# A change to a kernel

A Trainium2 kernel in Tile. Each change is traced through the code before it is run; then its result is given, and at the end why.

## The inputs

From the reference program:

~~~python
kernel_name = 'mk_gnn_ffn_d4_gnn_r16_d9afd5'
~~~

The reference program's inputs, by name, type and shape:

~~~text
x: float32 [625, 512]
src: int32 [20000]
dst: int32 [20000]
edge_type_32: int32 [20000]
edge_weight: float32 [20000]
edge_weight1: float32 [20000, 1]
L0_gnn_weight: float32 [8, 512, 512]
L0_gnn_bias: float32 [512]
L0_ffn_Wg: float32 [512, 16]
L0_ffn_bg: float32 [16]
L0_ffn_We: float32 [16, 512, 512]
L0_ffn_be: float32 [16, 512]
L1_gnn_W_conv: float32 [512, 128]
L1_gnn_b_conv: float32 [128]
L1_gnn_W_lin: float32 [128, 512]
L1_gnn_b_lin: float32 [512]
L1_ffn_gate_weight: float32 [1, 512, 8]
L1_ffn_experts: float32 [8, 512, 512]
L2_gnn_bases: float32 [8, 512, 512]
L2_gnn_w_comp: float32 [32, 8]
L2_gnn_h_bias: float32 [512]
L2_ffn_W_ih: float32 [4, 2048, 512]
L2_ffn_W_hh: float32 [4, 2048, 512]
L2_ffn_b_ih: float32 [4, 2048]
L2_ffn_b_hh: float32 [4, 2048]
L2_ffn_W_sel: float32 [4, 1536]
L2_ffn_b_sel: float32 [4]
L3_gnn_W1: float32 [512, 1024]
L3_gnn_att_src1: float32 [4, 256]
L3_gnn_att_dst1: float32 [4, 256]
L3_gnn_b1: float32 [1024]
L3_gnn_W2: float32 [1024, 1024]
L3_gnn_att_src2: float32 [4, 256]
L3_gnn_att_dst2: float32 [4, 256]
L3_gnn_b2: float32 [1024]
L3_gnn_fcW: float32 [1024, 512]
L3_gnn_fcb: float32 [512]
L3_ffn_r_w1: float32 [512, 128]
L3_ffn_r_b1: float32 [128]
L3_ffn_r_w2: float32 [128, 3]
L3_ffn_r_b2: float32 [3]
L3_ffn_wq0: float32 [512, 512]
L3_ffn_wk0: float32 [512, 512]
L3_ffn_wv0: float32 [512, 512]
L3_ffn_wo0: float32 [512, 512]
L3_ffn_wq1: float32 [512, 512]
L3_ffn_wk1: float32 [512, 256]
L3_ffn_wv1: float32 [512, 256]
L3_ffn_wo1: float32 [512, 512]
L3_ffn_wq2: float32 [512, 512]
L3_ffn_wk2: float32 [512, 64]
L3_ffn_wv2: float32 [512, 64]
L3_ffn_wo2: float32 [512, 512]
~~~

## The kernel

This version passes the check below. Parts that the changes do not touch are left out, as marked.

~~~python
from contextlib import ExitStack
import concourse.bass as bass
import concourse.tile as tile
from concourse import mybir
from concourse._compat import with_exitstack
from concourse.masks import make_identity
F32 = mybir.dt.float32
F16 = mybir.dt.float16
BF16 = mybir.dt.bfloat16
I32 = mybir.dt.int32
U32 = mybir.dt.uint32
AF = mybir.ActivationFunctionType
ALU = mybir.AluOpType
AX = mybir.AxisListType
PSUM = bass.MemoryType.PSUM
DRAM = bass.MemoryType.DRAM
N = 625
D = 512
E = 20000
P = 125
NT = N // P
DC = D // 128
EC = E // P
SPLIT = ((0, 512), (512, N))
class _Kernel:
    def __init__(self, tc, a, out):
        self.tc, self.nc, self.a, self.out = tc, tc.nc, a, out
    def row_bcast(self, ap, n, parts=P):
        return bass.AP(tensor=ap.tensor, offset=ap.offset, ap=[[0, parts], [1, n]])
    def layer_norm(self, pool):
        nc, x = self.nc, self.x
        st = pool.tile([P, NT, 6], F32, name="ln_st")
        mv = pool.tile([P, NT, 2], F32, name="ln_mv")
        rs = pool.tile([P, NT], F32, name="ln_rs")
        xn = pool.tile([P, NT, D], F32, name="ln_x")
# ... lines 36 to 46 left out
    def transpose_nodes(self, src, dst, psum):
        nc = self.nc
        for t in range(NT):
            ps = psum.tile([128, DC, P], F32, name="tr_ps")
            for c in range(DC):
                nc.tensor.transpose(ps[:, c, :], src[:, t, c * 128 : (c + 1) * 128], self.ident[:P, :P])
            nc.vector.tensor_copy(dst[:, :, t * P : (t + 1) * P], ps)
    def setup(self, ctx):
        tc, nc, a = self.tc, self.nc, self.a
        const = self.const = ctx.enter_context(tc.tile_pool(name="const", bufs=1))
        self.dram = ctx.enter_context(tc.tile_pool(name="dram", bufs=1, space=DRAM))
        self.x = const.tile([P, NT, D], F32, name="x")
        nc.sync.dma_start(self.x, a["x"].rearrange("(t p) c -> p t c", p=P))
        self.ident = const.tile([128, 128], F32, name="ident")
        make_identity(nc, self.ident)
        self.eps = const.tile([P, 1], F32, name="eps")
        nc.vector.memset(self.eps, 1e-5)
        self.ones = const.tile([128, 128], F32, name="ones")
        nc.vector.memset(self.ones, 1.0)
        self.iota = const.tile([P, N], F16, name="iota")
        nc.gpsimd.iota(self.iota, pattern=[[1, N]], base=0, channel_multiplier=0,
                       allow_small_or_imprecise_dtypes=True)
        self.node = const.tile([P, NT], F32, name="node")
# ... lines 70 to 72 left out
    def graph(self):
        tc, nc, a, const = self.tc, self.nc, self.a, self.const
        def edges(name, key, dtype):
            e = const.tile([P, EC], dtype, name=name)
            nc.sync.dma_start(e, a[key].rearrange("(p c) -> p c", p=P))
            return e
# ... lines 79 to 83 left out
        self.src = const.tile([P, EC], F32, name="src_f")
        self.dst = const.tile([P, EC], F32, name="dst_f")
        nc.vector.tensor_copy(self.src, self.src_i)
        nc.vector.tensor_copy(self.dst, dst_i)
        self.count = const.tile([P, NT, N], F32, name="count")
        self.deg_w = const.tile([P, NT], F32, name="deg_w")
        with tc.tile_pool(name="graph", bufs=1) as pool, tc.tile_pool(
            name="onehot", bufs=4
        ) as oh, tc.tile_pool(name="graph_ps", bufs=1, space=PSUM) as psum:
            w3 = pool.tile([P, EC, 3], BF16, name="w3")
            rest = pool.tile([P, EC], F32, name="w_rest")
# ... lines 95 to 99 left out
            R = N - 512
            main = [psum.tile([P, 512], F32, name=f"cnt{t}") for t in range(NT)]
            side = [psum.tile([P, 512], F32, name=f"cnt_side{i}") for i in range(2)]
# ... lines 103 to 106 left out
            for c in range(EC):
                s1 = oh.tile([P, N], BF16, name="src_1h")
                d1 = oh.tile([P, N], BF16, name="dst_1h")
# ... lines 110 to 123 left out
    def gather_sum(self, table, width, index, weight, finish):
        tc, nc = self.tc, self.nc
        with tc.tile_pool(name="gather", bufs=6) as gp, tc.tile_pool(
            name="wonehot", bufs=4
        ) as oh, tc.tile_pool(name="gather_ps", bufs=1, space=PSUM) as psum:
            acc = [psum.tile([P, 512], F32, name=f"acc{t}") for t in range(NT)]
            for c in range(EC):
                m = gp.tile([P, width], F32, name="msg")
                nc.gpsimd.indirect_dma_start(
                    out=m, out_offset=None, in_=table,
                    in_offset=bass.IndirectOffsetOnAxis(ap=index[:, c : c + 1], axis=0),
                )
                w1 = oh.tile([P, N], F32, name="dst_w")
                nc.vector.tensor_scalar(w1, self.iota, self.dst[:, c : c + 1], weight[:, c : c + 1],
                                        op0=ALU.is_equal, op1=ALU.mult)
                for t in range(NT):
                    nc.tensor.matmul(acc[t][:, :width], w1[:, t * P : (t + 1) * P], m,
                                     start=c == 0, stop=c == EC - 1)
            for t in range(NT):
                finish(t, acc[t][:, :width])
    def bias_row(self, pool, key, name="bias"):
        b = pool.tile([P, D], F32, name=name)
        self.nc.sync.dma_start(b, self.row_bcast(self.a[key], D))
        return b
    def inv_sqrt(self, pool, deg, name):
        nc = self.nc
        shape = list(deg.shape)
        r = pool.tile(shape, F32, name=name)
        pos = pool.tile(shape, F32, name=name + "_pos")
        nc.vector.tensor_scalar(r, deg, 1e-30, None, op0=ALU.max)
        nc.scalar.activation(r, r, AF.Sqrt)
        nc.vector.reciprocal(r, r)
        nc.vector.tensor_scalar(pos, deg, 0.0, None, op0=ALU.is_gt)
        nc.vector.tensor_mul(r, r, pos)
        return r
    def store(self):
        self.nc.sync.dma_start(self.out.rearrange("(t p) c -> p t c", p=P), self.x)
    def l0_gnn(self):
        tc, nc, a, x = self.tc, self.nc, self.a, self.x
        K = 8
        with ExitStack() as ctx:
            pool = ctx.enter_context(tc.tile_pool(name="ch", bufs=1))
            wp = ctx.enter_context(tc.tile_pool(name="ch_w", bufs=2))
            tp = ctx.enter_context(tc.tile_pool(name="ch_t", bufs=3))
            xn = self.layer_norm(pool)
            bias = self.bias_row(pool, "L0_gnn_bias")
            lap = pool.tile([P, NT, N], F32, name="lap")
            with tc.tile_pool(name="ch_deg", bufs=1) as dp, tc.tile_pool(
                name="ch_deg_ps", bufs=1, space=PSUM
            ) as psum:
                col = psum.tile([P, NT], F32, name="deg_col")
                row = psum.tile([P, 1024], F32, name="deg_row")
# ... lines 176 to 191 left out
            psum = ctx.enter_context(tc.tile_pool(name="ch_ps", bufs=1, space=PSUM))
            acc = [psum.tile([P, D], F32, name=f"ch_acc{t}") for t in range(NT)]
            prev, cur = None, xn
            for k in range(K):
                w = wp.tile([128, DC, D], F32, name="ch_wk")
                nc.sync.dma_start(w, a["L0_gnn_weight"][k].rearrange("(c p) o -> p c o", p=128))
                if k:
                    nxt = tp.tile([P, NT, D], F32, name="ch_x")
                    for t in range(NT):
                        ps = psum.tile([P, D], F32, name="ch_l", bufs=2)
# ... lines 202 to 211 left out
                xT = wp.tile([128, DC, N], F32, name="ch_xT")
                for t in range(NT):
                    ps = psum.tile([128, DC, P], F32, name="ch_tr")
# ... lines 215 to 225 left out
    def l0_ffn(self):
        tc, nc, a, x = self.tc, self.nc, self.a, self.x
        NE = 16
        with tc.tile_pool(name="sw", bufs=1) as pool, tc.tile_pool(
            name="sw_ps", bufs=2, space=PSUM
        ) as psum, tc.tile_pool(name="sw_ps1", bufs=1, space=PSUM) as ps1:
            wg = pool.tile([128, DC, NE], F32, name="wg")
            nc.sync.dma_start(wg, a["L0_ffn_Wg"].rearrange("(c p) e -> p c e", p=128))
            bg = pool.tile([1, NE], F32, name="bg")
            nc.sync.dma_start(bg, a["L0_ffn_bg"].rearrange("(o e) -> o e", o=1))
            xn = self.layer_norm(pool)
            mean = pool.tile([128, DC], F32, name="mean")
            pm = ps1.tile([128, DC], F32, name="mean_ps")
# ... lines 239 to 243 left out
            pl = ps1.tile([1, NE], F32, name="gate_ps")
            for c in range(DC):
                nc.tensor.matmul(pl, mean[:, c : c + 1], wg[:, c, :], start=c == 0, stop=c == DC - 1)
            sc = pool.tile([1, NE], F32, name="scores")
            st = pool.tile([1, 4], F32, name="sm")
# ... lines 249 to 253 left out
            mx = pool.tile([1, 8], F32, name="mx")
            ix = pool.tile([1, 8], U32, name="ix")
            nc.vector.max_with_indices(mx, ix, sc)
            e = nc.sync.value_load(ix[0:1, 0:1], min_val=0, max_val=NE - 1)
            w = pool.tile([128, DC, D], F32, name="we")
# ... lines 259 to 261 left out
            b = pool.tile([1, D], F32, name="be")
            nc.sync.dma_start(b, a["L0_ffn_be"][bass.ds(e, 1), :])
            pg = ps1.tile([P, 1], F32, name="gate_col")
            nc.tensor.matmul(pg, self.ones[:1, :P], mx[:, 0:1], start=True, stop=True)
            gate = pool.tile([P, 1], F32, name="gate")
            nc.vector.tensor_copy(gate, pg)
            xT = pool.tile([128, DC, N], F32, name="xT")
            self.transpose_nodes(xn, xT, psum)
            for t in range(NT):
                ps = psum.tile([P, D], F32, name="y_ps")
# ... lines 272 to 277 left out
    def l1_gnn(self):
        tc, nc, a, x = self.tc, self.nc, self.a, self.x
        H = 128
        with tc.tile_pool(name="gc", bufs=1) as pool:
            wc = pool.tile([128, DC, H], F32, name="wc")
            nc.sync.dma_start(wc, a["L1_gnn_W_conv"].rearrange("(c p) h -> p c h", p=128))
            wl = pool.tile([H, D], F32, name="wl")
            nc.sync.dma_start(wl, a["L1_gnn_W_lin"])
            bc = pool.tile([P, H], F32, name="bc")
            nc.sync.dma_start(bc, self.row_bcast(a["L1_gnn_b_conv"], H))
            bias = self.bias_row(pool, "L1_gnn_b_lin")
            table = self.dram.tile([N, H], F32, name="conv_table")
            xn = self.layer_norm(pool)
            deg = pool.tile([P, NT], F32, name="deg")
            nc.vector.tensor_scalar_add(deg, self.deg_w, 1.0)
            dinv = self.inv_sqrt(pool, deg, "dinv")
            h = pool.tile([P, NT, H], F32, name="h")
            agg = pool.tile([P, NT, H], F32, name="agg")
            with tc.tile_pool(name="gc_ps", bufs=2, space=PSUM) as psum:
                xT = pool.tile([128, DC, N], F32, name="xT")
                self.transpose_nodes(xn, xT, psum)
                for t in range(NT):
                    ps = psum.tile([P, H], F32, name="h_ps")
# ... lines 301 to 304 left out
            nc.sync.dma_start(table.rearrange("(t p) h -> p t h", p=P), h)
            def finish(t, ps):
                nc.vector.tensor_add(agg[:, t, :], ps, h[:, t, :])
                nc.vector.scalar_tensor_tensor(agg[:, t, :], agg[:, t, :], dinv[:, t : t + 1], bc,
                                               op0=ALU.mult, op1=ALU.add)
            self.gather_sum(table, H, self.src_i, self.ew, finish)
            with tc.tile_pool(name="gc_ps2", bufs=2, space=PSUM) as psum, tc.tile_pool(
                name="gc2", bufs=2
            ) as p2:
                for t in range(NT):
                    pt = psum.tile([H, P], F32, name="aggT_ps")
                    nc.tensor.transpose(pt, agg[:, t, :], self.ident[:P, :P])
                    aT = p2.tile([H, P], F32, name="aggT")
                    nc.scalar.copy(aT, pt)
                    ps = psum.tile([P, D], F32, name="lin_ps")
# ... lines 320 to 322 left out
    def l1_ffn(self):
        tc, nc, a, x = self.tc, self.nc, self.a, self.x
        NE, ITERS = 8, 8
        M = N // NE
        with ExitStack() as ctx:
            pool = ctx.enter_context(tc.tile_pool(name="ec", bufs=1))
            p2 = ctx.enter_context(tc.tile_pool(name="ec2", bufs=2))
            psum = ctx.enter_context(tc.tile_pool(name="ec_ps", bufs=2, space=PSUM))
            gw = pool.tile([128, DC, NE], F32, name="gw")
            nc.sync.dma_start(gw, a["L1_ffn_gate_weight"].rearrange("h (c p) e -> p (h c) e", p=128))
            xn = self.layer_norm(pool)
            xT = pool.tile([128, DC, N], F32, name="xT")
            self.transpose_nodes(xn, xT, psum)
            g = pool.tile([P, NT, NE], F32, name="gates")
            for t in range(NT):
                ps = psum.tile([P, NE], F32, name="small_ps")
# ... lines 339 to 342 left out
            for _ in range(ITERS):
                ps = psum.tile([P, NE], F32, name="small_ps")
                for t in range(NT):
                    nc.tensor.matmul(ps, self.ones[:P, :P], g[:, t, :], start=t == 0, stop=t == NT - 1)
                rc = p2.tile([P, NE], F32, name="rc")
                nc.vector.reciprocal(rc, ps)
                nc.vector.tensor_mul(g, g, rc[:, None, :].to_broadcast([P, NT, NE]))
                rr = p2.tile([P, NT], F32, name="rr")
# ... lines 351 to 353 left out
            before = pool.tile([P, NT, N], BF16, name="before")
# ... lines 355 to 357 left out
            gt = pool.tile([P, NT, NE], F32, name="greater")
            eq = pool.tile([P, NT, NE], F32, name="equal")
            scratch = pool.tile([P, N], BF16, name="scratch")
            for e in range(NE):
                pr = psum.tile([P, 1024], F32, name="row_ps", bufs=1)
# ... lines 363 to 366 left out
                row = p2.tile([P, N], F32, name="row")
# ... lines 368 to 376 left out
            sel = pool.tile([P, NT, NE], F32, name="sel")
            nc.vector.tensor_scalar(sel, gt, float(M), None, op0=ALU.is_lt)
            free = pool.tile([P, NT, NE], F32, name="free")
# ... lines 380 to 384 left out
            for e in range(NE):
                w = p2.tile([128, DC, D], F32, name="expert")
                nc.sync.dma_start(w, a["L1_ffn_experts"][e].rearrange("(c p) o -> p c o", p=128))
                for t in range(NT):
                    ps = psum.tile([P, D], F32, name="y_ps")
# ... lines 390 to 392 left out
                    nc.vector.scalar_tensor_tensor(x[:, t, :], ps, sel[:, t, e : e + 1], x[:, t, :],
                                                   op0=ALU.mult, op1=ALU.add)
    def l2_gnn(self):
        tc, nc, a, x = self.tc, self.nc, self.a, self.x
        R, NB = 32, 8
        table = self.dram.tile([R * N, D], F32, name="rel_table")
        with tc.tile_pool(name="rg", bufs=1) as pool, tc.tile_pool(name="rg2", bufs=2) as p2:
            bases = pool.tile([128, NB, DC, D], F32, name="bases")
            for b in range(NB):
                nc.sync.dma_start(bases[:, b], a["L2_gnn_bases"][b].rearrange("(c p) o -> p c o", p=128))
            wc = pool.tile([128, R, NB], F32, name="w_comp")
# ... lines 404 to 407 left out
            with tc.tile_pool(name="rg_ps", bufs=2, space=PSUM) as psum:
                xn = self.layer_norm(pool)
                xT = pool.tile([128, DC, N], F32, name="xT")
                self.transpose_nodes(xn, xT, psum)
                for r in range(R):
                    w = p2.tile([128, DC, D], F32, name="w_rel")
                    nc.scalar.activation(w, bases[:, 0], AF.Copy, scale=wc[:, r, 0:1])
                    wf = w.rearrange("p c o -> p (c o)")
                    for b in range(1, NB):
                        nc.vector.scalar_tensor_tensor(
                            wf, bases[:, b].rearrange("p c o -> p (c o)"), wc[:, r, b : b + 1], wf,
                            op0=ALU.mult, op1=ALU.add,
                        )
                    h = p2.tile([P, NT, D], F32, name="h_rel")
                    for t in range(NT):
                        ps = psum.tile([P, D], F32, name="h_ps")
                        for c in range(DC):
                            nc.tensor.matmul(ps, xT[:, c, t * P : (t + 1) * P], w[:, c, :],
                                             start=c == 0, stop=c == DC - 1)
                        nc.scalar.copy(h[:, t, :], ps)
                    nc.sync.dma_start(
                        table[r * N : (r + 1) * N, :].rearrange("(t p) o -> p t o", p=P), h
                    )
        with tc.tile_pool(name="rs", bufs=1) as pool:
            bias = self.bias_row(pool, "L2_gnn_h_bias")
            row = pool.tile([P, EC], F32, name="row_f")
            idx = pool.tile([P, EC], I32, name="row_i")
            nc.vector.tensor_copy(row, self.type_i)
            nc.vector.scalar_tensor_tensor(row, row, float(N), self.src, op0=ALU.mult, op1=ALU.add)
            nc.vector.tensor_copy(idx, row)
            def finish(t, ps):
                nc.vector.tensor_add(x[:, t, :], x[:, t, :], bias)
                nc.vector.tensor_add(x[:, t, :], ps, x[:, t, :])
            self.gather_sum(table, D, idx, self.ew1, finish)
    def l2_ffn(self):
        tc, nc, a, x = self.tc, self.nc, self.a, self.x
        S, G, B = 4, 8192, 16
        with ExitStack() as ctx:
            wpool = ctx.enter_context(tc.tile_pool(name="whh", bufs=1))
            whh = wpool.tile([128, S, DC, DC, D], F32, name="whh")
            for s in range(S):
                nc.sync.dma_start(
                    whh[:, s].rearrange("p k j n -> p k (j n)"),
                    a["L2_ffn_W_hh"][s].rearrange("k p n -> p k n"),
                )
            wsel = wpool.tile([128, 3 * DC, S], F32, name="wsel")
            nc.sync.dma_start(wsel, a["L2_ffn_W_sel"].rearrange("(k p) s -> p k s", p=128))
            gx = self.dram.tile([N, G], F32, name="gx")
            hs = self.dram.tile([N, D], F32, name="hs")
            xl = self.dram.tile([N, S], F32, name="xl")
            with ExitStack() as gin:
                pool = gin.enter_context(tc.tile_pool(name="gin", bufs=1))
                psum = gin.enter_context(tc.tile_pool(name="gin_ps", bufs=2, space=PSUM))
                xT = pool.tile([128, DC, N], F32, name="xT")
                with tc.tile_pool(name="gin_ln", bufs=1) as lp:
                    self.transpose_nodes(self.layer_norm(lp), xT, psum)
                p2 = gin.enter_context(tc.tile_pool(name="gin2", bufs=2))
                bsel = pool.tile([P, S], F32, name="bsel")
                nc.sync.dma_start(bsel, self.row_bcast(a["L2_ffn_b_sel"], S))
                xls = pool.tile([P, NT, S], F32, name="xls")
                for t in range(NT):
                    ps = psum.tile([P, S], F32, name="xl_ps")
                    for k in range(DC):
                        nc.tensor.matmul(ps, xT[:, k, t * P : (t + 1) * P], wsel[:, 2 * DC + k, :],
                                         start=k == 0, stop=k == DC - 1)
                    nc.vector.tensor_add(xls[:, t, :], ps, bsel)
                nc.sync.dma_start(xl.rearrange("(t p) s -> p t s", p=P), xls)
                wih = a["L2_ffn_W_ih"].rearrange("(k p) g -> p k g", p=128)
                for c in range(G // D):
                    cs = slice(c * D, (c + 1) * D)
                    w = p2.tile([128, DC, D], F32, name="wih")
                    nc.sync.dma_start(w, wih[:, :, cs])
                    b1 = p2.tile([P, D], F32, name="bih")
                    b2 = p2.tile([P, D], F32, name="bhh")
                    nc.scalar.dma_start(b1, self.row_bcast(a["L2_ffn_b_ih"][cs], D))
                    nc.scalar.dma_start(b2, self.row_bcast(a["L2_ffn_b_hh"][cs], D))
                    nc.gpsimd.tensor_add(b1, b1, b2)
                    for t in range(NT):
                        ps = psum.tile([P, D], F32, name="gx_ps")
                        o = p2.tile([P, D], F32, name="gxo", bufs=4)
                        for k in range(DC):
                            nc.tensor.matmul(ps, xT[:, k, t * P : (t + 1) * P], w[:, k, :],
                                             start=k == 0, stop=k == DC - 1)
                        nc.vector.tensor_add(o, ps, b1)
                        nc.sync.dma_start(gx[t * P : (t + 1) * P, cs], o)
            st = ctx.enter_context(tc.tile_pool(name="cell", bufs=1))
            wk = ctx.enter_context(tc.tile_pool(name="cellw", bufs=2))
            psum = ctx.enter_context(tc.tile_pool(name="cell_ps", bufs=2, space=PSUM))
            cT = st.tile([DC, 128], F32, name="c_state")
            hcT = st.tile([128, 2 * DC], F32, name="hc_T")
            hz = st.tile([128, DC, DC * DC], F32, name="h_spread")
            lg = st.tile([1, 8], F32, name="logits")
            nc.vector.memset(hz, 0.0)
            nc.vector.memset(lg, -3.0e38)
            def cell(gates, h, first=False):
                sg = wk.tile([DC, 3, 128], F32, name="sg")
                tg = wk.tile([DC, 128], F32, name="tg")
                nc.scalar.activation(sg, gates[:, 0 : 3 * 128], AF.Sigmoid)
                nc.scalar.activation(tg, gates[:, 3 * 128 :], AF.Tanh)
                if first:
                    nc.vector.tensor_mul(cT, sg[:, 0, :], tg)
                else:
                    ig = wk.tile([DC, 128], F32, name="ig")
                    nc.vector.tensor_mul(cT, cT, sg[:, 1, :])
                    nc.vector.tensor_mul(ig, sg[:, 0, :], tg)
                    nc.vector.tensor_add(cT, cT, ig)
                tcn = wk.tile([DC, 128], F32, name="tcn")
                nc.scalar.activation(tcn, cT, AF.Tanh)
                nc.vector.tensor_mul(h, sg[:, 2, :], tcn)
                ps = psum.tile([128, 2 * DC], F32, name="hc_ps")
                nc.tensor.transpose(ps[:, DC:], cT, self.ident[:DC, :DC])
                nc.tensor.transpose(ps[:, :DC], h, self.ident[:DC, :DC])
                nc.vector.tensor_copy(hcT, ps)
                nc.vector.tensor_copy(
                    hz[:, :, 0 : DC * DC : DC + 1],
                    ps[:, :DC, None].to_broadcast([128, DC, DC]),
                )
            g0 = st.tile([DC, 2, 256], F32, name="g0")
            h0 = st.tile([DC, 128], F32, name="h0")
            nc.sync.dma_start(
                g0, gx[0, :].rearrange("(q j s n) -> s j q n", q=2, j=DC, s=S)[0]
            )
            cell(g0.rearrange("j q n -> j (q n)"), h0, first=True)
            nc.sync.dma_start(hs[0, :].rearrange("(j n) -> j n", j=DC), h0)
            gx_rows = gx.rearrange("t (r n) -> (t r) n", r=8)
            xl_flat = xl.rearrange("(o t) s -> o (t s)", o=1)
            with tc.For_i(0, (N - 1) // B) as i:
                gxb = wk.tile([128, S, 256], F32, name="gxb")
                nc.sync.dma_start(
                    gxb.rearrange("p s n -> p (s n)"), gx_rows[bass.ds(i * (8 * B) + 8, 8 * B), :]
                )
                xlb = wk.tile([1, B, S], F32, name="xlb")
                nc.sync.dma_start(
                    xlb.rearrange("o t s -> o (t s)"), xl_flat[:, bass.ds(i * (S * B) + S, S * B)]
                )
                hb = wk.tile([DC, B, 128], F32, name="hb")
                for t in range(B):
                    pl = psum.tile([1, S], F32, name="lg_ps")
                    for k in range(2 * DC):
                        nc.tensor.matmul(pl, hcT[:, k : k + 1], wsel[:, k, :],
                                         start=k == 0, stop=k == 2 * DC - 1)
                    nc.vector.tensor_add(lg[:, :S], pl, xlb[:, t, :])
                    mx = wk.tile([1, 8], F32, name="mx")
                    ix = wk.tile([1, 8], U32, name="ix")
                    nc.vector.max_with_indices(mx, ix, lg)
                    s = nc.tensor.value_load(ix[0:1, 0:1], min_val=0, max_val=S - 1)
                    pg = psum.tile([DC, D], F32, name="gate_ps")
                    for k in range(DC):
                        for j in range(DC):
                            nc.tensor.matmul(
                                pg, hz[:, k, j * DC : (j + 1) * DC],
                                whh[:, bass.ds(s, 1), k, j, :].rearrange("p o n -> p (o n)"),
                                start=k == 0 and j == 0, stop=False,
                            )
                    for q in range(2):
                        nc.tensor.matmul(
                            pg[:, q * 256 : (q + 1) * 256],
                            self.ident[:, t * 8 + q * DC : t * 8 + (q + 1) * DC],
                            gxb[:, bass.ds(s, 1), :].rearrange("p o n -> p (o n)"),
                            start=False, stop=q == 1,
                        )
                    cell(pg, hb[:, t, :])
                nc.sync.dma_start(
                    hs[bass.ds(i * B + 1, B), :].rearrange("t (j n) -> j t n", j=DC), hb
                )
            for t in range(NT):
                hsb = wk.tile([P, D], F32, name="hsb")
                nc.sync.dma_start(hsb, hs[t * P : (t + 1) * P, :])
                nc.vector.tensor_add(x[:, t, :], x[:, t, :], hsb)
    def l3_gnn(self):
        tc, nc, a, x = self.tc, self.nc, self.a, self.x
        HEADS, HID = 4, 256
        HC = HEADS * HID
        with ExitStack() as ctx:
            pool = ctx.enter_context(tc.tile_pool(name="ga", bufs=1))
            p2 = ctx.enter_context(tc.tile_pool(name="ga2", bufs=2))
            xn = self.layer_norm(pool)
            cnt = pool.tile([P, NT, N], F32, name="cnt_loops")
            neg = pool.tile([P, NT, N], F32, name="neg")
            for t in range(NT):
                nc.vector.scalar_tensor_tensor(cnt[:, t, :], self.iota, self.node[:, t : t + 1],
                                               self.count[:, t, :], op0=ALU.is_equal, op1=ALU.add)
                nc.vector.tensor_scalar(neg[:, t, :], cnt[:, t, :], 0.0, -1e30, op0=ALU.is_equal,
                                        op1=ALU.mult)
            fT = pool.tile([128, HC // 128, N], F32, name="fT")
            with tc.tile_pool(name="ga_tr", bufs=2, space=PSUM) as psum:
                self.transpose_nodes(xn, fT[:, :DC, :], psum)
            def layer(n, kc):
                h = pool.tile([P, NT, HC], F32, name="h")
                att = pool.tile([P, 2, HC], F32, name="att")
                nc.sync.dma_start(att[:, 0, :], self.row_bcast(a[f"L3_gnn_att_src{n}"], HC))
                nc.sync.dma_start(att[:, 1, :], self.row_bcast(a[f"L3_gnn_att_dst{n}"], HC))
                b = pool.tile([128, HC // 128], F32, name="b")
                nc.sync.dma_start(b, a[f"L3_gnn_b{n}"].rearrange("(c p) -> p c", p=128))
                al = pool.tile([P, 2, HEADS, NT], F32, name="al")
                scr = pool.tile([P, HID], F32, name="scr")
                wsrc = a[f"L3_gnn_W{n}"].rearrange("(c p) o -> p c o", p=128)
                with tc.tile_pool(name="ga_h", bufs=2, space=PSUM) as psum:
                    for lo in range(0, HC, 512):
                        w = p2.tile([128, 8, 512], F32, name="w")
                        nc.sync.dma_start(w[:, :kc], wsrc[:, :, lo : lo + 512])
                        for t in range(NT):
                            ps = psum.tile([P, 512], F32, name="h_ps")
                            for c in range(kc):
                                nc.tensor.matmul(ps, fT[:, c, t * P : (t + 1) * P], w[:, c, :],
                                                 start=c == 0, stop=c == kc - 1)
                            nc.scalar.copy(h[:, t, lo : lo + 512], ps)
                for t in range(NT):
                    for hd in range(HEADS):
                        for s in range(2):
                            cs = slice(hd * HID, (hd + 1) * HID)
                            nc.vector.scalar_tensor_tensor(
                                scr, h[:, t, cs], 1.0, att[:, s, cs], op0=ALU.mult, op1=ALU.mult,
                                accum_out=al[:, s, hd, t : t + 1],
                            )
                with tc.tile_pool(name="ga_ps", bufs=2, space=PSUM) as psum:
                    for hd in range(HEADS):
                        attention(h, al, b, hd, psum)
            def attention(h, al, b, hd, psum):
                pr = psum.tile([P, 1024], F32, name="blk_ps")
                for t in range(NT):
                    o = t * P if t < 4 else 512
                    nc.tensor.transpose(pr[:, o : o + P],
                                        al[:, 0, hd, t : t + 1].to_broadcast([P, P]),
                                        self.ident[:P, :P])
                row = p2.tile([P, N], F32, name="row")
                nc.scalar.copy(row[:, : 4 * P], pr[:, : 4 * P])
                nc.scalar.copy(row[:, 4 * P :], pr[:, 512 : 512 + P])
                m = p2.tile([P, NT], F32, name="m")
                sm = p2.tile([P, NT], F32, name="sm")
                ad = al[:, 1, hd, :]
                pT = p2.tile([P, NT, N], F32, name="pT", bufs=1)
                z = p2.tile([P, NT, N], F32, name="z", bufs=1)
# ... lines 641 to 657 left out
                for c in range(HID // 128):
                    cc = hd * (HID // 128) + c
                    ps = psum.tile([128, 1024], F32, name="o_ps")
# ... lines 661 to 668 left out
            with tc.tile_pool(name="ga_fc", bufs=2, space=PSUM) as psum:
                w = p2.tile([128, 8, 512], F32, name="w")
                nc.sync.dma_start(w, a["L3_gnn_fcW"].rearrange("(c p) o -> p c o", p=128))
                for t in range(NT):
                    ps = psum.tile([P, D], F32, name="fc_ps")
# ... lines 674 to 678 left out
    def transpose_square(self, src, dst, t, psum):
        nc = self.nc
        ps = psum.tile([P, 1024], F32, name="blk_ps")
        for k in range(NT):
            o = k * P if k < 4 else 512
            nc.tensor.transpose(ps[:, o : o + P], src[:, k * P : (k + 1) * P], self.ident[:P, :P])
        ts = slice(t * P, (t + 1) * P)
        nc.scalar.copy(dst[:, :4, ts], ps[:, : 4 * P].rearrange("p (k q) -> p k q", q=P))
        nc.vector.tensor_copy(dst[:, 4, ts], ps[:, 512 : 512 + P])
    def l3_ffn(self):
        tc, nc, a, x = self.tc, self.nc, self.a, self.x
        HEADS, DK, NO, RH = 8, 64, 3, 128
        with ExitStack() as ctx:
            pool = ctx.enter_context(tc.tile_pool(name="at", bufs=1))
            p2 = ctx.enter_context(tc.tile_pool(name="at2", bufs=2))
            r1 = pool.tile([128, DC, RH], F32, name="r1")
            nc.sync.dma_start(r1, a["L3_ffn_r_w1"].rearrange("(c p) h -> p c h", p=128))
            rb1 = pool.tile([RH, 1], F32, name="rb1")
            nc.sync.dma_start(rb1, a["L3_ffn_r_b1"].rearrange("(p o) -> p o", o=1))
            r2 = pool.tile([RH, NO], F32, name="r2")
            nc.sync.dma_start(r2, a["L3_ffn_r_w2"])
            rb2 = pool.tile([1, NO], F32, name="rb2")
            nc.sync.dma_start(rb2, a["L3_ffn_r_b2"].rearrange("(o e) -> o e", o=1))
            xn = self.layer_norm(pool)
            xT = pool.tile([128, DC, N], F32, name="xT")
            mean = pool.tile([128, DC], F32, name="mean")
            hid = pool.tile([RH, 1], F32, name="hid")
            sc = pool.tile([1, 8], F32, name="scores")
            st = pool.tile([1, 4], F32, name="sm")
            mx = pool.tile([1, 8], F32, name="mx")
            ix = pool.tile([1, 8], U32, name="ix")
            with tc.tile_pool(name="at_ps0", bufs=1, space=PSUM) as ps1:
                self.transpose_nodes(xn, xT, ps1)
                pm = ps1.tile([128, DC], F32, name="mean_ps")
# ... lines 713 to 717 left out
                ph = ps1.tile([RH, 1], F32, name="hid_ps")
# ... lines 719 to 721 left out
                pl = ps1.tile([1, NO], F32, name="lg_ps")
# ... lines 723 to 733 left out
            for name in ("wq", "wk", "wv", "wo"):
                w = pool.tile([128, DC, D], F32, name=name)
# ... lines 736 to 740 left out
            qT = pool.tile([128, DC, N], F32, name="qT")
            kT = pool.tile([128, DC, N], F32, name="kT")
            v = pool.tile([P, NT, D], F32, name="v")
            oT = pool.tile([128, DC, N], F32, name="oT")
            psum = ctx.enter_context(tc.tile_pool(name="at_ps", bufs=2, space=PSUM))
            for dst, w in ((qT, wq), (kT, wk)):
                for m in range(DC):
                    ps = psum.tile([128, 1024], F32, name="big_ps")
# ... lines 749 to 753 left out
            for t in range(NT):
                ps = psum.tile([P, 1024], F32, name="big_ps")
# ... lines 756 to 760 left out
            for hd in range(HEADS):
                rows, m = slice((hd % 2) * DK, (hd % 2 + 1) * DK), hd // 2
                pT = p2.tile([P, NT, N], F32, name="pT")
                for t in range(NT):
                    ps = psum.tile([P, 1024], F32, name="big_ps")
# ... lines 766 to 768 left out
                    sm = p2.tile([P, 4], F32, name="smx")
                    nc.vector.tensor_reduce(sm[:, 0:1], ps[:, :N], axis=AX.X, op=ALU.max)
                    nc.vector.tensor_scalar_mul(sm[:, 1:2], sm[:, 0:1], -scale)
                    p = p2.tile([P, N], F32, name="p")
# ... lines 773 to 777 left out
                ps = psum.tile([128, 1024], F32, name="big_ps")
# ... lines 779 to 783 left out
            for t in range(NT):
                ps = psum.tile([P, 1024], F32, name="big_ps")
# ... lines 786 to 789 left out
_STAGES = ("l0_gnn", "l0_ffn", "l1_gnn", "l1_ffn", "l2_gnn", "l2_ffn", "l3_gnn", "l3_ffn")
@with_exitstack
def kernel_body(ctx: ExitStack, tc, a, out):
    k = _Kernel(tc, a, out)
    k.setup(ctx)
    for stage in _STAGES:
        getattr(k, stage)()
    k.store()
def _layouts(a):
    import numpy as np
    a = {k: np.asarray(v) for k, v in a.items()}
# ... lines 801 to 810 left out
        sets = []
# ... lines 812 to 820 left out
def kernel(**inputs):
# ... lines 822 to 825 left out
    for name, v in _layouts(inputs).items():
        arrays[f"in_{name}"] = v
        aps[name] = nc.dram_tensor(
            f"in_{name}", v.shape, mybir.dt.from_np(v.dtype), kind="ExternalInput"
        ).ap()
    out = nc.dram_tensor("out", (N, D), F32, kind="ExternalOutput").ap()
# ... lines 832 to 836 left out
~~~

## The check

Each version is built for the chip and then run in the instruction-level simulator with its race detector on. The run must end, and the outputs must be finite and agree with the reference within bounds. A version can fail by a data race, a semaphore race, a deadlock, NaN or inf, wrong values, a read of memory that it has not written, or a refusal by the build. The simulator fills memory that was never written with NaN and refuses most reads of bytes that still belong to an earlier tile. Tile gives a tile its slot at its first write; tiles of one tag take their slots in the order in which the code first writes them, while other ready work may be reordered; a deadlock over slots is found when the kernel is built.

## Change 1, to the kernel above

~~~diff
--- before.py
+++ after.py
@@ -441,20 +441,32 @@
             self.gather_sum(table, D, idx, self.ew1, finish)
     def l2_ffn(self):
         tc, nc, a, x = self.tc, self.nc, self.a, self.x
-        S, G, B = 4, 8192, 16
+        S, G, ROW = 4, 8192, 2052
         with ExitStack() as ctx:
             wpool = ctx.enter_context(tc.tile_pool(name="whh", bufs=1))
             whh = wpool.tile([128, S, DC, DC, D], F32, name="whh")
             for s in range(S):
-                nc.sync.dma_start(
-                    whh[:, s].rearrange("p k j n -> p k (j n)"),
-                    a["L2_ffn_W_hh"][s].rearrange("k p n -> p k n"),
-                )
-            wsel = wpool.tile([128, 3 * DC, S], F32, name="wsel")
-            nc.sync.dma_start(wsel, a["L2_ffn_W_sel"].rearrange("(k p) s -> p k s", p=128))
-            gx = self.dram.tile([N, G], F32, name="gx")
+                for j in range(DC):
+                    rows = a["L2_ffn_W_hh"][s, j].rearrange("(b n) (j g) -> n b j g", n=32, g=D)
+                    for b in range(DC):
+                        nc.sync.dma_start(whh[32 * j : 32 * j + 32, s, b, :, 0:256], rows[:, b, :, 256:512])
+                        nc.sync.dma_start(whh[32 * j : 32 * j + 32, s, b, :, 256:512], rows[:, b, :, 0:256])
+            wsel = wpool.tile([128, DC, S], F32, name="wsel")
+            nc.sync.dma_start(
+                wsel, a["L2_ffn_W_sel"][2 * D : 3 * D, :].rearrange("(k p) s -> p k s", p=128)
+            )
+            wrep = wpool.tile([128, 2, 128], F32, name="wrep")
+            nc.vector.memset(wrep, 0.0)
+            wt = a["L2_ffn_W_sel"].tensor
+            for j in range(DC):
+                for v in range(2):
+                    nc.scalar.dma_start(
+                        wrep[32 * j : 32 * j + S, v, :],
+                        bass.AP(tensor=wt, offset=a["L2_ffn_W_sel"].offset + (v * D + j * 128) * S,
+                                ap=[[1, S], [S, 128]]),
+                    )
+            gxp = self.dram.tile([N, DC, 3, ROW], BF16, name="gxp")
             hs = self.dram.tile([N, D], F32, name="hs")
-            xl = self.dram.tile([N, S], F32, name="xl")
             with ExitStack() as gin:
                 pool = gin.enter_context(tc.tile_pool(name="gin", bufs=1))
                 psum = gin.enter_context(tc.tile_pool(name="gin_ps", bufs=2, space=PSUM))
@@ -464,17 +476,28 @@
                 p2 = gin.enter_context(tc.tile_pool(name="gin2", bufs=2))
                 bsel = pool.tile([P, S], F32, name="bsel")
                 nc.sync.dma_start(bsel, self.row_bcast(a["L2_ffn_b_sel"], S))
+                def summands(out, value, shape):
+                    rest = p2.tile([P] + shape, F32, name="rest_%d" % len(shape))
+                    nc.scalar.copy(out[:, 0], value)
+                    nc.gpsimd.tensor_sub(rest, value, out[:, 0])
+                    nc.scalar.copy(out[:, 1], rest)
+                    nc.vector.tensor_sub(out[:, 2], rest, out[:, 1])
                 xls = pool.tile([P, NT, S], F32, name="xls")
+                xl3 = pool.tile([P, 3, NT, S], BF16, name="xl3")
                 for t in range(NT):
                     ps = psum.tile([P, S], F32, name="xl_ps")
                     for k in range(DC):
-                        nc.tensor.matmul(ps, xT[:, k, t * P : (t + 1) * P], wsel[:, 2 * DC + k, :],
+                        nc.tensor.matmul(ps, xT[:, k, t * P : (t + 1) * P], wsel[:, k, :],
                                          start=k == 0, stop=k == DC - 1)
                     nc.vector.tensor_add(xls[:, t, :], ps, bsel)
-                nc.sync.dma_start(xl.rearrange("(t p) s -> p t s", p=P), xls)
+                summands(xl3, xls, [NT, S])
+                for t in range(NT):
+                    for j in range(DC):
+                        nc.scalar.dma_start(gxp[t * P : (t + 1) * P, j, :, 4 * D :], xl3[:, :, t, :])
                 wih = a["L2_ffn_W_ih"].rearrange("(k p) g -> p k g", p=128)
                 for c in range(G // D):
                     cs = slice(c * D, (c + 1) * D)
+                    off, j, s0 = (256, 0)[c // 8], c // 2 % 4, c % 2 * 2
                     w = p2.tile([128, DC, D], F32, name="wih")
                     nc.sync.dma_start(w, wih[:, :, cs])
                     b1 = p2.tile([P, D], F32, name="bih")
@@ -484,96 +507,147 @@
                     nc.gpsimd.tensor_add(b1, b1, b2)
                     for t in range(NT):
                         ps = psum.tile([P, D], F32, name="gx_ps")
-                        o = p2.tile([P, D], F32, name="gxo", bufs=4)
+                        o = p2.tile([P, D], F32, name="gxo")
+                        o3 = p2.tile([P, 3, D], BF16, name="gxo3")
                         for k in range(DC):
                             nc.tensor.matmul(ps, xT[:, k, t * P : (t + 1) * P], w[:, k, :],
                                              start=k == 0, stop=k == DC - 1)
                         nc.vector.tensor_add(o, ps, b1)
-                        nc.sync.dma_start(gx[t * P : (t + 1) * P, cs], o)
-            st = ctx.enter_context(tc.tile_pool(name="cell", bufs=1))
-            wk = ctx.enter_context(tc.tile_pool(name="cellw", bufs=2))
-            psum = ctx.enter_context(tc.tile_pool(name="cell_ps", bufs=2, space=PSUM))
-            cT = st.tile([DC, 128], F32, name="c_state")
-            hcT = st.tile([128, 2 * DC], F32, name="hc_T")
-            hz = st.tile([128, DC, DC * DC], F32, name="h_spread")
-            lg = st.tile([1, 8], F32, name="logits")
-            nc.vector.memset(hz, 0.0)
-            nc.vector.memset(lg, -3.0e38)
-            def cell(gates, h, first=False):
-                sg = wk.tile([DC, 3, 128], F32, name="sg")
-                tg = wk.tile([DC, 128], F32, name="tg")
-                nc.scalar.activation(sg, gates[:, 0 : 3 * 128], AF.Sigmoid)
-                nc.scalar.activation(tg, gates[:, 3 * 128 :], AF.Tanh)
-                if first:
-                    nc.vector.tensor_mul(cT, sg[:, 0, :], tg)
-                else:
-                    ig = wk.tile([DC, 128], F32, name="ig")
-                    nc.vector.tensor_mul(cT, cT, sg[:, 1, :])
-                    nc.vector.tensor_mul(ig, sg[:, 0, :], tg)
-                    nc.vector.tensor_add(cT, cT, ig)
-                tcn = wk.tile([DC, 128], F32, name="tcn")
-                nc.scalar.activation(tcn, cT, AF.Tanh)
-                nc.vector.tensor_mul(h, sg[:, 2, :], tcn)
-                ps = psum.tile([128, 2 * DC], F32, name="hc_ps")
-                nc.tensor.transpose(ps[:, DC:], cT, self.ident[:DC, :DC])
-                nc.tensor.transpose(ps[:, :DC], h, self.ident[:DC, :DC])
-                nc.vector.tensor_copy(hcT, ps)
-                nc.vector.tensor_copy(
-                    hz[:, :, 0 : DC * DC : DC + 1],
-                    ps[:, :DC, None].to_broadcast([128, DC, DC]),
-                )
-            g0 = st.tile([DC, 2, 256], F32, name="g0")
-            h0 = st.tile([DC, 128], F32, name="h0")
-            nc.sync.dma_start(
-                g0, gx[0, :].rearrange("(q j s n) -> s j q n", q=2, j=DC, s=S)[0]
-            )
-            cell(g0.rearrange("j q n -> j (q n)"), h0, first=True)
-            nc.sync.dma_start(hs[0, :].rearrange("(j n) -> j n", j=DC), h0)
-            gx_rows = gx.rearrange("t (r n) -> (t r) n", r=8)
-            xl_flat = xl.rearrange("(o t) s -> o (t s)", o=1)
-            with tc.For_i(0, (N - 1) // B) as i:
-                gxb = wk.tile([128, S, 256], F32, name="gxb")
-                nc.sync.dma_start(
-                    gxb.rearrange("p s n -> p (s n)"), gx_rows[bass.ds(i * (8 * B) + 8, 8 * B), :]
-                )
-                xlb = wk.tile([1, B, S], F32, name="xlb")
-                nc.sync.dma_start(
-                    xlb.rearrange("o t s -> o (t s)"), xl_flat[:, bass.ds(i * (S * B) + S, S * B)]
-                )
-                hb = wk.tile([DC, B, 128], F32, name="hb")
-                for t in range(B):
-                    pl = psum.tile([1, S], F32, name="lg_ps")
-                    for k in range(2 * DC):
-                        nc.tensor.matmul(pl, hcT[:, k : k + 1], wsel[:, k, :],
-                                         start=k == 0, stop=k == 2 * DC - 1)
-                    nc.vector.tensor_add(lg[:, :S], pl, xlb[:, t, :])
-                    mx = wk.tile([1, 8], F32, name="mx")
-                    ix = wk.tile([1, 8], U32, name="ix")
-                    nc.vector.max_with_indices(mx, ix, lg)
-                    s = nc.tensor.value_load(ix[0:1, 0:1], min_val=0, max_val=S - 1)
-                    pg = psum.tile([DC, D], F32, name="gate_ps")
-                    for k in range(DC):
-                        for j in range(DC):
-                            nc.tensor.matmul(
-                                pg, hz[:, k, j * DC : (j + 1) * DC],
-                                whh[:, bass.ds(s, 1), k, j, :].rearrange("p o n -> p (o n)"),
-                                start=k == 0 and j == 0, stop=False,
-                            )
-                    for q in range(2):
-                        nc.tensor.matmul(
-                            pg[:, q * 256 : (q + 1) * 256],
-                            self.ident[:, t * 8 + q * DC : t * 8 + (q + 1) * DC],
-                            gxb[:, bass.ds(s, 1), :].rearrange("p o n -> p (o n)"),
-                            start=False, stop=q == 1,
-                        )
-                    cell(pg, hb[:, t, :])
-                nc.sync.dma_start(
-                    hs[bass.ds(i * B + 1, B), :].rearrange("t (j n) -> j t n", j=DC), hb
-                )
+                        summands(o3, o, [D])
+                        for s in range(2):
+                            at = (s0 + s) * D + off
+                            nc.sync.dma_start(gxp[t * P : (t + 1) * P, j, :, at : at + 256],
+                                              o3[:, :, s * 256 : (s + 1) * 256])
+            self.recurrence(ctx, whh, wrep, gxp, hs)
+            pool = ctx.enter_context(tc.tile_pool(name="hsb", bufs=2))
             for t in range(NT):
-                hsb = wk.tile([P, D], F32, name="hsb")
+                hsb = pool.tile([P, D], F32, name="hsb")
                 nc.sync.dma_start(hsb, hs[t * P : (t + 1) * P, :])
                 nc.vector.tensor_add(x[:, t, :], x[:, t, :], hsb)
+    def recurrence(self, ctx, whh, wrep, gxp, hs):
+        tc, nc = self.tc, self.nc
+        S, ROW, HB = 4, 2052, 5
+        PE, DVE, ACT, SP = nc.tensor, nc.vector, nc.scalar, nc.sync
+        st = ctx.enter_context(tc.tile_pool(name="cell", bufs=1))
+        psum = ctx.enter_context(tc.tile_pool(name="cell_ps", bufs=1, space=PSUM))
+        f = lambda name, *shape: st.tile([128, *shape], F32, name=name)
+        c, cf, ig, so, tg, tcn, ow, hT = (f(n, 128) for n in ("c", "cf", "ig", "so", "tg", "tcn", "ow", "hT"))
+        sif, scr, pa, hb = f("sif", 256), f("scr", 2, 128), f("pa", 2), f("hb", 2 * HB, 128)
+        mx = st.tile([1, 8], F32, name="mx")
+        ix = st.tile([1, 8], U32, name="ix")
+        gs = st.tile([128, ROW], BF16, name="gs")
+        pick = st.tile([128, 128], BF16, name="pick")
+        quarter = f("quarter", DC)
+        three = st.tile([128, 1], BF16, name="three")
+        sets = f("sets", S)
+        A = psum.tile([128, D], F32, name="gate_a")
+        B = psum.tile([128, D], F32, name="gate_b")
+        lg = psum.tile([1, D], F32, name="logits")
+        nc.vector.tensor_reduce(
+            quarter, self.ident[:, : 3 * DC].rearrange("p (j q) -> p j q", q=3), axis=AX.X, op=ALU.add
+        )
+        nc.vector.tensor_copy(
+            pick.rearrange("p (j r) -> p j r", r=32), quarter[:, :, None].to_broadcast([128, DC, 32])
+        )
+        nc.vector.tensor_copy(three, quarter[:, 0:1])
+        nc.vector.tensor_reduce(
+            sets, self.ident.rearrange("p (j r) -> p r j", r=32)[:, :S, :], axis=AX.X, op=ALU.add
+        )
+        nc.vector.memset(gs, 0.0)
+        nc.vector.memset(c, 0.0)
+        nc.vector.memset(lg[:, :8], -3.0e38)
+        sem = lambda n: tc.alloc_semaphore("cell_" + n)
+        s_gx, s_free, s_a, s_b, s_lg, s_act, s_c, s_v, s_pc, s_ph, s_h, s_ix, s_t, s_o0, s_o1 = (
+            sem(n) for n in "gx free a b lg act c v pc ph h ix t out0 out1".split()
+        )
+        s_out = (s_o0, s_o1)
+        def after(ins, s, value):
+            return ins.wait_op(s, value, "sem-ge")
+        def gates(s, wait=None):
+            for j in range(DC):
+                q = slice(32 * j, 32 * j + 32)
+                m = PE.matmul(A[q, :384], pick[:, q], gs[:, s * D + 128 : (s + 1) * D],
+                              start=True, stop=wait is None)
+            if wait is None:
+                m.then_inc(s_a)
+            for j in range(DC):
+                q = slice(32 * j, 32 * j + 32)
+                m = PE.matmul(B[q, :128], pick[:, q], gs[:, s * D : s * D + 128],
+                              start=True, stop=wait is None)
+            m.then_inc(s_free if wait else s_b)
+            if wait is None:
+                PE.drain().then_inc(s_free)
+                return
+            for out, lo, hi, done in ((A[:, :384], 128, D, s_a), (B[:, :128], 0, 128, s_b)):
+                for b in range(DC):
+                    for j in range(DC):
+                        m = PE.matmul(out[32 * j : 32 * j + 32], hT[:, 32 * b : 32 * b + 32],
+                                      whh[:, s, b, j, lo:hi], start=False, stop=b == DC - 1)
+                        if wait:
+                            wait(m)
+                            wait = None
+                m.then_inc(done)
+        with tc.tile_critical():
+            after(PE.nop(), s_gx, 16)
+            gates(0)
+            step, rows, picks = (PE.alloc_register("cell_" + n) for n in ("step", "rows", "picks"))
+            PE.reg_mov(step, 1)
+            PE.reg_mov(rows, 32)
+            PE.reg_mov(picks, 2)
+            with PE.Fori(0, N - 1):
+                after(PE.matmul(lg[:, :S], three, gs[:, S * D :], start=True, stop=False), s_gx, rows)
+                after(PE.matmul(lg[:, :S], pa[:, 0:1], sets, start=False, stop=False), s_pc, step)
+                after(PE.matmul(lg[:, :S], pa[:, 1:2], sets, start=False, stop=True), s_ph, step).then_inc(s_lg)
+                after(PE.reg_add(rows, rows, 16), s_ix, picks)
+                s = PE.value_load(ix[0:1, 0:1], min_val=0, max_val=S - 1)
+                for arm in PE.Switch(s, S):
+                    gates(arm, lambda m: after(m, s_t, step))
+                PE.reg_add(step, step, 1)
+                PE.reg_add(picks, picks, 2)
+            for t in range(N):
+                after(ACT.activation(sif, A[:, 128:384], AF.Sigmoid), s_a, t + 1).then_inc(s_act)
+                ACT.activation(tg, A[:, 0:128], AF.Tanh).then_inc(s_act)
+                after(ACT.activation(so, B[:, 0:128], AF.Sigmoid), s_b, t + 1).then_inc(s_act)
+                after(ACT.activation(tcn, c, AF.Tanh), s_c, t + 1).then_inc(s_act)
+            for t in range(N):
+                h = hb[:, t % (2 * HB), :]
+                after(DVE.tensor_mul(cf, sif[:, 128:256], c), s_act, 4 * t + 1).then_inc(s_v)
+                after(DVE.tensor_mul(ig, sif[:, 0:128], tg), s_act, 4 * t + 2).then_inc(s_v)
+                after(DVE.tensor_add(c, cf, ig), s_v, 3 * t + 2).then_inc(s_c)
+                if t < N - 1:
+                    after(
+                        DVE.scalar_tensor_tensor(scr[:, 0], c, 1.0, wrep[:, 1], op0=ALU.mult,
+                                                 op1=ALU.mult, accum_out=pa[:, 0:1]), s_c, t + 1,
+                    ).then_inc(s_pc)
+                after(DVE.tensor_mul(ow, so, wrep[:, 0]), s_act, 4 * t + 3).then_inc(s_v)
+                if t < N - 1:
+                    DVE.wait_ge(s_v, 3 * t + 3)
+                    after(
+                        DVE.scalar_tensor_tensor(scr[:, 1], ow, 1.0, tcn, op0=ALU.mult,
+                                                 op1=ALU.mult, accum_out=pa[:, 1:2]), s_act, 4 * t + 4,
+                    ).then_inc(s_ph)
+                if t >= 2 * HB:
+                    DVE.wait_ge(s_out[t // HB % 2], 16 * (t // HB // 2))
+                after(DVE.tensor_mul(h, so, tcn), s_act, 4 * t + 4).then_inc(s_h)
+                if t < N - 1:
+                    after(DVE.max(mx, lg[:, :8]), s_lg, t + 1).then_inc(s_ix)
+                    after(DVE.max_index(ix, mx, lg[:, :8]), s_ix, 2 * t + 1).then_inc(s_ix)
+                    after(DVE.transpose(hT, h), s_h, t + 1).then_inc(s_t)
+            for t in range(N):
+                d = SP.dma_start(gs[: 3 * DC, :], gxp[t].rearrange("j q g -> (j q) g"))
+                if t:
+                    after(d, s_free, t)
+                d.then_inc(s_gx, 16)
+                if t % HB == HB - 1:
+                    g = t // HB
+                    after(
+                        SP.dma_start(
+                            hs[g * HB : (g + 1) * HB, :].rearrange("t (j n) -> j t n", j=DC),
+                            hb.rearrange("(j r) t n -> j r t n", r=32)[:, 0, g % 2 * HB : (g % 2 + 1) * HB, :],
+                        ), s_h, t + 1,
+                    ).then_inc(s_out[g % 2], 16)
+            for k in range(2):
+                SP.wait_ge(s_out[k], 16 * ((N // HB + 1 - k) // 2))
     def l3_gnn(self):
         tc, nc, a, x = self.tc, self.nc, self.a, self.x
         HEADS, HID = 4, 256
~~~

### Trace

1. Hunks in order.
- `whh` reloaded in 32-partition blocks with gate halves swapped; `wsel` cut to the x rows; new `wrep`; `gx`, `xl` become bf16 `gxp [625,4,3,2052]`.
- `summands` splits fp32 into three bf16 terms; tags `rest_1`, `rest_2`, `xl3`.
- `off, j, s0` per chunk `c`.
- `gxo` drops to 2 slots, `gxo3` is added; the `For_i` cell and its Tile waits go; `recurrence` brings 15 manual semaphores and PSUM tiles `A`, `B`, `lg`.

2. Is all of `gxp` written, in the right place? Old columns are `(q j s n)` with n=256. c=0 gives off 256, j 0, s0 0. c=9 gives off 0, j 0, s0 2. c=15 gives off 0, j 3, s0 2, `at` 1024 and 1536. Columns 0..2047 are covered for every j, and 2048..2051 come from `xl3`. The old order i,f,o,g becomes o,g,i,f, the same swap as in the `whh` loads. So `B`=o, `A[:,0:128]`=g (Tanh), `sif`=i,f. Consistent.

3. Recurrent product. `h[32j+r, n]` holds element 128j+n for every r. The Trainium skill, "VectorE: DVE Perf Modes", states that the DVE transpose works on independent 32×32 blocks. So `hT[32j'+n', 32b+r]` = element 128j'+32b+n'. `whh[32j'+n', s, b]` is row 32b+n' of `W_hh[s,j']`. The indices meet.

4. Selectors. `quarter[p,j]`=1 for p in 3j..3j+2, the `(j q)` rows of `gs`. Rows 12..127 of `gs` are zeroed by `memset(gs, 0.0)`. `three` sums rows 0..2. `wrep[32j+s, v, n]` = `W_sel[vD+128j+n, s]`, zero elsewhere; v=0 multiplies h (via `ow`·`tcn`) and v=1 multiplies c, as with the old `hcT`. `sets` folds partitions 32j+s into column s. The logits equal the old ones.

5. PSUM flags. The Trainium skill, "PSUM — Partial Sum Buffer", states that a starting matmul clears bits, not data, over its bank and written quadrants only. Each `A[q]` and `B[q]` start hits its own quadrant, and the `whh` matmuls add onto the same columns. `lg[:,4:8]` keeps -3e38 through `start=True`. The three tiles are 2 KiB each, one bank apiece.

6. Operand legality. Outputs start at 0/32/64/96 with operands at partition 0; the Trainium skill, "TensorE: Matmul & The Clock Gate", lists those four positions, and also notes a bus limitation on quadrant 3. The output at 96 is new to this kernel. Each matmul pairs equal dtypes. `gpsimd.tensor_sub` touches SBUF only. The 4-byte runs of the `wrep` load are slow rather than wrong.

7. SBUF during `gin`, bytes per partition, rounded to 32.
- const as printed: 10240+512+32+512+1280+32+1280+12512+32 = 26432, plus five edge tiles at 640 if the left-out lines hold five, giving 29632.
- `wpool`: 131072+64+1024 = 132160.
- `gin`: 10016+32+96+128 = 10272.
- `gin2`: 16384+8192+4096+6144+4096+192 = 39104.
- Total 211168 against about 212,800. It fits by about 1,600.
- The `cell` pool, about 16 KiB, opens after `gin` closes.

8. Counts per step t (PE trip i serves t=i+1).
- `s_free`: 1 after `gates(0)`, i+2 after trip i. The load of row t waits `t`.
- `s_gx`: the nop waits 16, trip 0 waits 32, trip 623 waits 10000 = 16·625. Load t+1 waits for `s_free`, which follows the wait on load t, so one load is in flight and each wait is its full count.
- `s_pc`, `s_ph`, `s_t`: 624 increments, `step` runs 1..624.
- `s_ix`: 2 per step, `picks` runs 2..1248.
- `s_act`: 4 per step; `s_v`: 3 per step, waits 3t+2 and 3t+3.
No wait exceeds what is produced.

9. Cycle? Trip 0 needs load 1 (`s_free`≥1, given), `pa` from DVE t=0 (needs `s_act`≥4, from `s_a`, `s_b`=1 and `s_c`=1), then `s_lg`=1, `s_ix`=2, `s_t`=1. On SP at t=4 the store waits `s_h`≥5, which needs only load 4, issued before it. Load 5 stands behind it and is first needed in trip 4. No loop closes.

10. Can `gs` be overwritten early? Its readers in trip i are the first `lg` matmul and eight `pick` matmuls. `s_free` rides on the last, and matmuls complete in program order by the TensorE page. Before the loop the `drain` carries it. Safe.

11. `A`, `B` rewritten while ACT reads? The `pick` matmuls of step t+1 follow the `s_ph` wait, whose producer waited `s_act`≥4t+4. All four activations are done. ACT reads `A` while PE writes `B`, another bank. `tg` has no wait but sits behind the `s_a` wait in the FIFO queue.

12. `lg`, `mx`, `ix`. The next `start=True` on `lg` follows the `s_ix`≥`picks` wait. `max_index` waits for `max` through `2t+1`. `value_load` follows the waiting `reg_add` on the PE sequencer. The next write of `ix` needs `s_lg`≥t+2, from a matmul behind the `Switch`, which consumes the loaded value. This edge closes too.

13. DVE and ACT buffers.
- `c` read by `cf` at t+1: chain `s_act`←`s_a`←`s_t`←transpose, which is later than the add at t.
- `c` rewritten at t+1 only after `s_act`≥4t+6, past the `tcn` read.
- `sif`, `tg`, `so`, `tcn` rewritten after `s_a`/`s_b`≥t+2, behind `s_t`, which waited `s_h`.
- `hT` at t: behind `s_act`≥4t+4, hence `s_b`≥t+1, the last PE read.
- `pa` at t: behind `s_a`≥t+1, later than its PE reads.
- `ow`: explicit `wait_ge(s_v, 3t+3)`.
Each same-engine read has a semaphore ahead of it.

14. `hb` ring. t=10 (slot 0) waits `s_out[0]`≥16, the store of group 0. t=15 waits `s_out[1]`≥16. t=624 is group 124 and waits `s_out[0]`≥992, 62 stores, up to group 122. A later store on the same semaphore needs `s_h` from after that wait, so it cannot fill the count. Final waits are 63·16 and 62·16, matching 63 even and 62 odd groups, so `hs` has landed before the section ends.

15. Weighing. No printed line yields a certain fault: indices, counts and orderings close. What stays open is at build time: the margin of about 1,600 bytes, the output at partition 96, and register-valued waits with `Fori` and `Switch` inside `tile_critical`, on which the Trainium skill does not say. A refusal is the likeliest failure, a race report on `ix` the next. The riskiest new access is the reload of `gs` under PE's reads, closed by `after(d, s_free, t)`. The version is expected to pass, with moderate confidence.

Verdict before the run: it passes the check (chance of passing: 50 in 100).

### Result

The version passed the check. It also gave the right result on a Trainium2 chip.

## Why change 1 passed

A near version read memory that it had not written, or went out of bounds:

~~~text
RuntimeError: Attempt to read data for psum tensor gate_a_11509 (id: 454) accessed memory that's potentially conflicting with
  - tr_ps_10100 (line 50, id: 368)
~~~

From that version to this one (the hunks that bear on the fault; 4 others are left out):

~~~diff
--- before.py
+++ after.py
@@ -566,12 +567,15 @@
             for j in range(DC):
                 q = slice(32 * j, 32 * j + 32)
-                PE.matmul(A[q, :384], pick[:, q], gs[:, s * D + 128 : (s + 1) * D],
-                          start=True, stop=wait is None)
+                m = PE.matmul(A[q, :384], pick[:, q], gs[:, s * D + 128 : (s + 1) * D],
+                              start=True, stop=wait is None)
+            if wait is None:
+                m.then_inc(s_a)
             for j in range(DC):
                 q = slice(32 * j, 32 * j + 32)
                 m = PE.matmul(B[q, :128], pick[:, q], gs[:, s * D : s * D + 128],
                               start=True, stop=wait is None)
-            m.then_inc(s_free)
+            m.then_inc(s_free if wait else s_b)
             if wait is None:
+                PE.drain().then_inc(s_free)
                 return
             for out, lo, hi, done in ((A[:, :384], 128, D, s_a), (B[:, :128], 0, 128, s_b)):
@@ -587,6 +591,4 @@
             after(PE.nop(), s_gx, 16)
             gates(0)
-            PE.nop().then_inc(s_a)
-            PE.nop().then_inc(s_b)
             step, rows, picks = (PE.alloc_register("cell_" + n) for n in ("step", "rows", "picks"))
             PE.reg_mov(step, 1)
~~~

The most fragile place is the first read of `A` (`gate_a`) and `B`. Step t=0 comes from `gates(0)` outside the loop, and the activation `after(ACT.activation(sif, A[:, 128:384], AF.Sigmoid), s_a, t + 1)` is held only by `s_a`≥1. Inside `tile_critical` the synchronisation is hand-written.

The deciding rule is in the Trainium skill, "PSUM — Partial Sum Buffer": a nop runs on the sequencer, which waits only for earlier instructions to be dispatched, so an increment on a trailing nop is no completion signal. The increment belongs on the matmul itself or on a drain.

This version does that. `if wait is None: m.then_inc(s_a)` rides on the fourth `A` matmul, `m.then_inc(s_free if wait else s_b)` on the fourth `B` matmul, and `s_free` moves to `PE.drain()`. Matmuls complete in program order, so all four quadrants are written by then.

The near version raised both semaphores with `PE.nop().then_inc(s_a)` and `PE.nop().then_inc(s_b)`. ScalarE could then read `A` before the `pick` matmuls had written it, while its bank still held `tr_ps` from `transpose_nodes`. That matches `gate_a_11509` conflicting with `tr_ps_10100`. The message does not name the reader; the t=0 Sigmoid is the likely one, as the first ScalarE reader of `A`. The near version on a chip: not run.

The trace in hindsight. The forecast was right. Steps 8 to 14 decided it.

One gap remains: step 8 omits `s_a` and `s_b`, and step 9 takes "`s_a`, `s_b`=1" as given without asking which instruction carries the increment. That is where the near version broke; step 10 asked it only for `s_free`.

Step 7 guessed five edge tiles, so its margin of about 1,600 bytes rests on left-out lines, as does step 6's "new to this kernel". The result settles the doubts of step 15: the space fits, the output at partition 96 builds, register-valued waits with `Fori` and `Switch` are accepted, and no race on `ix` was reported.

To carry over. When a change replaces Tile's ordering with hand-written semaphores around PSUM matmuls, check which instruction carries each increment, the peeled first step included: it can be the producing matmul, a later matmul (matmuls complete in program order) or a drain, but not a bare trailing nop.
